# Residual-input prefetch for the FFN tail, and how that tail interleaves with the last attention units

A Trainium2 kernel in Tile, reviewed for correctness before it was run.

## The reference

~~~python
import numpy as np
import jax
import jax.numpy as jnp
def _softmax(x, axis=-1):
    return jax.nn.softmax(x, axis=axis)
def _gelu(x):
    return jax.nn.gelu(x, approximate=True)
def _silu(x):
    return jax.nn.silu(x)
def _sigmoid(x):
    return jax.nn.sigmoid(x)
def _layernorm(x, axis=-1, eps=1e-05):
    m = jnp.mean(x, axis=axis, keepdims=True)
    v = jnp.var(x, axis=axis, keepdims=True)
    return (x - m) / jnp.sqrt(v + eps)
def _scatter_add(tgt, idx, src, axis=0):
    return tgt.at[idx].add(src)
def _segment_sum(src, seg, n):
    return jax.ops.segment_sum(src, seg, n)
kernel_name = 'mk_seq_preln_d1_jaxref_r8_0c1830'
def setup_inputs(seed: int=0):
    np.random.seed(seed)
    _w = jnp.asarray
    def _L0_attn_setup():
        import jax, jax.numpy as jnp
        import numpy as np
        D, B, L, E, H, F = (6, 4, 256, 128, 16, 512)
        DH = E // H
        DECAY = 16.0
        CSCALE = 1.0
        EPS = 1e-05
        def _ln(x, w, b):
            m = jnp.mean(x, axis=-1, keepdims=True)
            v = jnp.mean(jnp.square(x - m), axis=-1, keepdims=True)
            return (x - m) * jax.lax.rsqrt(v + EPS) * w + b
        key = jax.random.key(seed)
        ks = jax.random.split(key, 10)
        s = 0.02
        f32 = jnp.float32
        return {'x': jax.random.normal(ks[0], (B, L, E), f32), 'Wq': jax.random.normal(ks[1], (D, E, E), f32) * s, 'Wk': jax.random.normal(ks[2], (D, E, E), f32) * s, 'bq': jnp.zeros((D, E), f32), 'bk': jnp.zeros((D, E), f32), 'ln1_w': jnp.ones((D, E), f32), 'ln1_b': jnp.zeros((D, E), f32), 'ln2_w': jnp.ones((D, E), f32), 'ln2_b': jnp.zeros((D, E), f32), 'ln3_w': jnp.ones((D, E), f32), 'ln3_b': jnp.zeros((D, E), f32), 'W1': jax.random.normal(ks[3], (D, F, E), f32) * s, 'b1': jnp.zeros((D, F), f32), 'W2': jax.random.normal(ks[4], (D, E, F), f32) * s, 'b2': jnp.zeros((D, E), f32)}
    _L0_attn_in = _L0_attn_setup()
    def _L0_ffn_setup():
        import jax, jax.numpy as jnp
        import numpy as np
        D_IN, D_HID = (128, 512)
        def _ternary(key, shape):
            return jax.random.randint(key, shape, -1, 2).astype(jnp.float32)
        def _tlin(x, w, s):
            return jnp.einsum('bsi,oi->bso', x, w) * s
        key = jax.random.key(seed)
        ks = jax.random.split(key, 12)
        inv = lambda fan: 1.0 / np.sqrt(fan).astype(np.float32)
        return {'x': jax.random.normal(ks[0], (4, 256, D_IN), dtype=jnp.float32), 'w1_w': _ternary(ks[1], (D_HID, D_IN)), 'w1_s': jax.random.uniform(ks[2], (D_HID,), dtype=jnp.float32) * inv(D_IN), 'w2_w': _ternary(ks[3], (D_HID, D_IN)), 'w2_s': jax.random.uniform(ks[4], (D_HID,), dtype=jnp.float32) * inv(D_IN), 'h1_w': _ternary(ks[5], (D_HID, D_HID)), 'h1_s': jax.random.uniform(ks[6], (D_HID,), dtype=jnp.float32) * inv(D_HID), 'h2_w': _ternary(ks[7], (D_HID, D_HID)), 'h2_s': jax.random.uniform(ks[8], (D_HID,), dtype=jnp.float32) * inv(D_HID), 'w3_w': _ternary(ks[9], (D_IN, D_HID)), 'w3_s': jax.random.uniform(ks[10], (D_IN,), dtype=jnp.float32) * inv(D_HID)}
    _L0_ffn_in = _L0_ffn_setup()
    _d = {'L0_attn_x': _L0_attn_in['x'], 'L0_attn_Wq': _L0_attn_in['Wq'], 'L0_attn_Wk': _L0_attn_in['Wk'], 'L0_attn_bq': _L0_attn_in['bq'], 'L0_attn_bk': _L0_attn_in['bk'], 'L0_attn_ln1_w': _L0_attn_in['ln1_w'], 'L0_attn_ln1_b': _L0_attn_in['ln1_b'], 'L0_attn_ln2_w': _L0_attn_in['ln2_w'], 'L0_attn_ln2_b': _L0_attn_in['ln2_b'], 'L0_attn_ln3_w': _L0_attn_in['ln3_w'], 'L0_attn_ln3_b': _L0_attn_in['ln3_b'], 'L0_attn_W1': _L0_attn_in['W1'], 'L0_attn_b1': _L0_attn_in['b1'], 'L0_attn_W2': _L0_attn_in['W2'], 'L0_attn_b2': _L0_attn_in['b2'], 'L0_ffn_w1_w': _L0_ffn_in['w1_w'], 'L0_ffn_w1_s': _L0_ffn_in['w1_s'], 'L0_ffn_w2_w': _L0_ffn_in['w2_w'], 'L0_ffn_w2_s': _L0_ffn_in['w2_s'], 'L0_ffn_h1_w': _L0_ffn_in['h1_w'], 'L0_ffn_h1_s': _L0_ffn_in['h1_s'], 'L0_ffn_h2_w': _L0_ffn_in['h2_w'], 'L0_ffn_h2_s': _L0_ffn_in['h2_s'], 'L0_ffn_w3_w': _L0_ffn_in['w3_w'], 'L0_ffn_w3_s': _L0_ffn_in['w3_s']}
    _x0 = _d['L0_attn_x']
    _d['L0_attn_x'] = jax.random.normal(jax.random.fold_in(jax.random.key(seed), 1), (8, 512, 128), dtype=_x0.dtype)
    del _x0
    return _d
def reference(L0_attn_x, L0_attn_Wq, L0_attn_Wk, L0_attn_bq, L0_attn_bk, L0_attn_ln1_w, L0_attn_ln1_b, L0_attn_ln2_w, L0_attn_ln2_b, L0_attn_ln3_w, L0_attn_ln3_b, L0_attn_W1, L0_attn_b1, L0_attn_W2, L0_attn_b2, L0_ffn_w1_w, L0_ffn_w1_s, L0_ffn_w2_w, L0_ffn_w2_s, L0_ffn_h1_w, L0_ffn_h1_s, L0_ffn_h2_w, L0_ffn_h2_s, L0_ffn_w3_w, L0_ffn_w3_s):
    def _L0_attn_ref(x, Wq, Wk, bq, bk, ln1_w, ln1_b, ln2_w, ln2_b, ln3_w, ln3_b, W1, b1, W2, b2):
        import jax, jax.numpy as jnp
        import numpy as np
        D, B, L, E, H, F = (6, 4, 256, 128, 16, 512)
        DH = E // H
        DECAY = 16.0
        CSCALE = 1.0
        EPS = 1e-05
        def _ln(x, w, b):
            m = jnp.mean(x, axis=-1, keepdims=True)
            v = jnp.mean(jnp.square(x - m), axis=-1, keepdims=True)
            return (x - m) * jax.lax.rsqrt(v + EPS) * w + b
        seq = x.shape[1]
        pos = jnp.arange(seq)
        rel = jnp.exp(-jnp.abs(pos[:, None] - pos[None, :]).astype(x.dtype) / DECAY)
        inv_sqrt_d = 1.0 / np.sqrt(DH)
        def layer(h, p):
            wq, wk, bq_, bk_, l1w, l1b, l2w, l2b, l3w, l3b, w1, b1_, w2, b2_ = p
            bh, sl, _ = h.shape
            q = (h @ wq.T + bq_).reshape(bh, sl, H, DH)
            k = (h @ wk.T + bk_).reshape(bh, sl, H, DH)
            scores = jnp.einsum('blhd,bmhd->bhlm', q, k) * inv_sqrt_d
            w_avg = jax.nn.softmax(scores, axis=-1).mean(axis=1)
            new_w = jax.nn.softmax(CSCALE * w_avg + rel[None], axis=-1)
            sa = jnp.einsum('blm,bme->ble', new_w, h)
            h1 = _ln(h + sa, l1w, l1b)
            h2 = _ln(h1, l2w, l2b)
            ff = jax.nn.relu(h2 @ w1.T + b1_) @ w2.T + b2_
            return (_ln(h2 + ff, l3w, l3b), None)
        out, _ = jax.lax.scan(layer, x, (Wq, Wk, bq, bk, ln1_w, ln1_b, ln2_w, ln2_b, ln3_w, ln3_b, W1, b1, W2, b2))
        return out
    def _L0_ffn_ref(x, w1_w, w1_s, w2_w, w2_s, h1_w, h1_s, h2_w, h2_s, w3_w, w3_s):
        import jax, jax.numpy as jnp
        import numpy as np
        D_IN, D_HID = (128, 512)
        def _ternary(key, shape):
            return jax.random.randint(key, shape, -1, 2).astype(jnp.float32)
        def _tlin(x, w, s):
            return jnp.einsum('bsi,oi->bso', x, w) * s
        h = jax.nn.silu(_tlin(x, w1_w, w1_s)) * _tlin(x, w2_w, w2_s)
        h = jax.nn.gelu(_tlin(h, h1_w, h1_s), approximate=False)
        h = jax.nn.gelu(_tlin(h, h2_w, h2_s), approximate=False)
        return _tlin(h, w3_w, w3_s)
    x = L0_attn_x
    x = x + _L0_attn_ref(_layernorm(x, axis=-1), L0_attn_Wq, L0_attn_Wk, L0_attn_bq, L0_attn_bk, L0_attn_ln1_w, L0_attn_ln1_b, L0_attn_ln2_w, L0_attn_ln2_b, L0_attn_ln3_w, L0_attn_ln3_b, L0_attn_W1, L0_attn_b1, L0_attn_W2, L0_attn_b2)
    x = x + _L0_ffn_ref(_layernorm(x, axis=-1), L0_ffn_w1_w, L0_ffn_w1_s, L0_ffn_w2_w, L0_ffn_w2_s, L0_ffn_h1_w, L0_ffn_h1_s, L0_ffn_h2_w, L0_ffn_h2_s, L0_ffn_w3_w, L0_ffn_w3_s)
    return x
_drawn_inputs = setup_inputs
def setup_inputs(seed=0):
    import zlib
    import numpy as np
    out = dict(_drawn_inputs(seed))
    spreads = {'L0_attn_bq': (0.0, 0.1),
     'L0_attn_bk': (0.0, 0.1),
     'L0_attn_ln1_w': (1.0, 0.2),
     'L0_attn_ln1_b': (0.0, 0.1),
     'L0_attn_ln2_w': (1.0, 0.2),
     'L0_attn_ln2_b': (0.0, 0.1),
     'L0_attn_ln3_w': (1.0, 0.2),
     'L0_attn_ln3_b': (0.0, 0.1),
     'L0_attn_b1': (0.0, 0.1),
     'L0_attn_b2': (0.0, 0.1)}
    factors = {}
    for name, (base, spread) in spreads.items():
        noise = np.random.default_rng([zlib.crc32(name.encode()), seed]).standard_normal(out[name].shape)
        drawn = base * np.exp(spread * noise) if base else spread * noise
        out[name] = jnp.asarray(drawn.astype(out[name].dtype))
    for name, factor in factors.items():
        out[name] = (out[name] * factor).astype(out[name].dtype)
    return out
~~~

## The kernel before

This version deadlocked:

~~~text
DeadlockException: Deadlock detected!
Tile x_out3_35469 (needed by I-35470, InstDMACopy from kernel.py::81) is waiting for a slot of tag 'x' of pool 'state' (bufs=2); all of that tag's slots are held by x_out1_35124, x_out2_35305.
Tile v_2_35407 (needed by I-35421, InstTensorTensor from kernel.py::149) is waiting for a slot of tag 'u' of pool 'work' (bufs=1); all of that tag's slots are held by u_5_7_35355.
If the tiles on a line above must be live at the same time, raise bufs= for their tag or give some of them another tag.
  line 606, in kernel: with tile.TileContext(nc) as tc:
~~~

~~~python
import math
from contextlib import ExitStack
import concourse.bass as bass
import concourse.tile as tile
from concourse import mybir
from concourse.masks import make_identity
from concourse._compat import with_exitstack
F32 = mybir.dt.float32
F32R = mybir.dt.float32r
I32 = mybir.dt.int32
AF = mybir.ActivationFunctionType
ALU = mybir.AluOpType
AX = mybir.AxisListType
PSUM = bass.MemoryType.PSUM
P = 128
H = 16
STRIPS = 4
PER_STRIP = H // STRIPS
QB = 32
DECAY = 16.0
EPS = 1e-5
LOW12 = -(1 << 12)
ROWS = ["ln1_w", "ln1_b", "ln2_w", "ln2_b", "ln3_w", "ln3_b", "b2"]
@with_exitstack
def attn_stack_then_ffn(ctx: ExitStack, tc: tile.TileContext, a: dict, out: bass.AP):
    nc = tc.nc
    ctx.enter_context(tc.manual_schedule())
    x = a["x"]
    B, L, E = x.shape
    D = a["bq_col"].shape[1]
    F = a["w1t"].shape[2]
    HID = a["f_w1t"].shape[1]
    assert E == P and L == 512
    LC = L // P
    FC = F // P
    HC = HID // P
    NB = P // QB
    ISD = 1.0 / math.sqrt(E // H)
    EW = E + 4
    const = ctx.enter_context(tc.tile_pool(name="const", bufs=1))
    wts = ctx.enter_context(tc.tile_pool(name="wts", bufs=1))
    state = ctx.enter_context(tc.tile_pool(name="state", bufs=1))
    proj = ctx.enter_context(tc.tile_pool(name="proj", bufs=2))
    epool = ctx.enter_context(tc.tile_pool(name="e", bufs=5))
    work = ctx.enter_context(tc.tile_pool(name="work", bufs=2))
    small = ctx.enter_context(tc.tile_pool(name="small", bufs=6))
    ps_big = ctx.enter_context(tc.tile_pool(name="ps_big", bufs=6, space=PSUM))
    ps_fix = ctx.enter_context(tc.tile_pool(name="ps_fix", bufs=1, space=PSUM))
    ps_one = ctx.enter_context(tc.tile_pool(name="ps_one", bufs=1, space=PSUM))
    ident = const.tile([P, P], F32, name="ident")
    make_identity(nc, ident)
    one_head = const.tile([P, PER_STRIP], F32, name="one_head")
    nc.vector.tensor_reduce(
        one_head, ident.rearrange("p (i j d) -> p j i d", i=STRIPS, j=PER_STRIP), AX.XY, ALU.add
    )
    mask = const.tile([P, PER_STRIP, QB], F32, name="mask")
    nc.vector.tensor_copy(mask, one_head.unsqueeze(2).to_broadcast([P, PER_STRIP, QB]))
    pick = const.tile([P, QB], F32, name="pick")
    nc.vector.tensor_reduce(
        pick, ident.rearrange("p (j l) -> p l j", j=PER_STRIP), AX.X, ALU.add
    )
    neg_half = const.tile([P, LC], F32, name="neg_half")
    nc.vector.memset(neg_half, -0.5)
    eps = const.tile([P, LC], F32, name="eps")
    nc.vector.memset(eps, EPS)
    decay = const.tile([P, 2 * LC - 1, P], F32, name="decay")
    nc.gpsimd.iota(
        decay, pattern=[[P, 2 * LC - 1], [-1, P]], base=-(LC - 1) * P, channel_multiplier=1,
        allow_small_or_imprecise_dtypes=True,
    )
    nc.scalar.activation(decay, decay, AF.Abs)
    nc.scalar.activation(decay, decay, AF.Exp, scale=-1.0 / DECAY)
    nc.scalar.activation(decay, decay, AF.Exp)
    hs = []
    for b in range(B):
        hs.append(state.tile([P, LC, EW], F32, tag=f"h{b}", name=f"h{b}"))
        nc.vector.memset(hs[b][:, :, E : E + 1], 1.0)
    x_in = {}
    def load_x(b, n):
        t = state.tile([P, LC, E], F32, tag="x", name=f"x_{n}", bufs=2)
        nc.sync.dma_start(t, x[b].rearrange("(c p) e -> p c e", p=P))
        return t
    for b in range(2):
        x_in[b] = load_x(b, f"in{b}")
    lay = {}
    def load_layer(d):
        qk = wts.tile([P, 2, E], F32, tag="wqk", name=f"wqk_{d}", bufs=2)
        nc.sync.dma_start(qk, a["wqk"][d].rearrange("t e o -> e t o"))
        w1 = wts.tile([P, F], F32, tag="w1", name=f"w1_{d}", bufs=2)
        nc.sync.dma_start(w1, a["w1t"][d])
        w2 = wts.tile([P, FC, E], F32, tag="w2", name=f"w2_{d}", bufs=2)
        nc.sync.dma_start(w2, a["w2t"][d].rearrange("(c p) e -> p c e", p=P))
        r = wts.tile([P, len(ROWS), E], F32, tag="rows", name=f"rows_{d}", bufs=2)
        nc.sync.dma_start(
            r.rearrange("p k e -> p (k e)"),
            a["rows"][d].rearrange("k e -> (k e)").partition_broadcast(P),
        )
        rows = {name: r[:, k, :] for k, name in enumerate(ROWS)}
        b2s = wts.tile([P, E], F32, tag="b2s", name=f"b2s_{d}", bufs=2)
        nc.gpsimd.tensor_tensor(b2s, rows["ln2_b"], rows["b2"], ALU.add)
        rows["b2s"] = b2s
        lay[d] = (qk, w1, w2, rows)
    cols = {}
    for name, shape in (
        ("bq_col", [P, D]), ("bk_col", [P, D]), ("b1_col", [P, D * FC]),
        ("ln2w_col", [P, D]), ("ln2b_col", [P, D]), ("f_w1s_col", [P, HC]),
        ("f_w2s_col", [P, HC]), ("f_h1s_col", [P, HC]), ("f_h2s_col", [P, HC]),
    ):
        cols[name] = wts.tile(shape, F32, tag=name, name=name)
        nc.scalar.dma_start(cols[name], a[name])
    load_layer(0)
    fw1 = wts.tile([P, HID], F32, name="fw1")
    fw2 = wts.tile([P, HID], F32, name="fw2")
    fh1 = wts.tile([P, HC, HID], F32, name="fh1")
    fh2 = wts.tile([P, HC, HID], F32, name="fh2")
    fw3 = wts.tile([P, HC, E], F32, name="fw3")
    fw3s = wts.tile([P, E], F32, name="fw3s")
    def load_ffn():
        nc.sync.dma_start(fw1, a["f_w1t"])
        nc.sync.dma_start(fw2, a["f_w2t"])
        nc.sync.dma_start(fh1, a["f_h1t"].rearrange("(c p) o -> p c o", p=P))
        nc.sync.dma_start(fh2, a["f_h2t"].rearrange("(c p) o -> p c o", p=P))
        nc.sync.dma_start(fw3, a["f_w3t"].rearrange("(c p) o -> p c o", p=P))
        nc.sync.dma_start(fw3s, a["f_w3s"].partition_broadcast(P))
    bqs = wts.tile([P, D], F32, name="bqs")
    nc.vector.tensor_scalar_mul(bqs, cols["bq_col"], ISD)
    acc = ps_fix.tile([P, L], F32, name="acc")
    def one(shape, n):
        return ps_one.tile(shape, F32, tag="one", name=n)
    def ring(shape, n):
        return ps_big.tile(shape, F32, tag="big", name=n)
    def row(t):
        return t.unsqueeze(1).to_broadcast([P, LC, E])
    class Norm:
        def __init__(self, src, dst, n):
            self.src, self.dst = src, dst
            self.st = small.tile([P, LC, 6], F32, tag="st", name=f"st_{n}")
            self.mv = small.tile([P, LC, 2], F32, tag="mv", name=f"mv_{n}")
            self.rs = small.tile([P, LC], F32, tag="rs", name=f"rs_{n}")
        def stats(self, lo, hi):
            for c in range(lo, hi):
                nc.vector.bn_stats(self.st[:, c, :], self.src[:, c, :])
        def aggregate(self):
            for c in range(LC):
                nc.vector.bn_aggr(self.mv[:, c, :], self.st[:, c, :])
            nc.gpsimd.tensor_tensor(self.rs, self.mv[:, :, 1], eps, ALU.add)
            nc.gpsimd.tensor_tensor(self.rs, self.rs, neg_half, ALU.pow)
        def centre(self):
            nc.gpsimd.tensor_tensor(
                self.dst, self.src, self.mv[:, :, 0:1].to_broadcast([P, LC, E]), ALU.subtract
            )
        def scale(self):
            nc.gpsimd.tensor_tensor(
                self.dst, self.dst, self.rs.unsqueeze(2).to_broadcast([P, LC, E]), ALU.mult
            )
    def transpose(pt, src):
        for c in range(LC):
            nc.tensor.transpose(pt[:, c * P : (c + 1) * P], src[:, c, :], ident)
    def transposed(src, n):
        pt = one([P, L], f"pt_{n}")
        transpose(pt, src)
        return pt
    units = [(d, b) for d in range(D) for b in range(B)]
    U = len(units)
    PAIRS = LC * STRIPS * 2
    class Unit:
        def __init__(self, u):
            self.u = u
            self.d, self.b = units[u]
            self.n = f"{self.d}_{self.b}"
            self.h = hs[self.b]
            self.stacks = {}
        def norm_in(self):
            self.ln = Norm(x_in.pop(self.b), self.h[:, :, 0:E], f"in{self.b}")
        def turn_h(self, pt):
            transpose(pt, self.h[:, :, 0:E])
            self.hT = work.tile([P, L], F32, tag="hT", name=f"hT_{self.n}", bufs=1)
            return lambda: nc.scalar.copy(self.hT, pt)
        def project_k(self):
            d = self.d
            pk = one([P, L], f"pk_{self.n}")
            self.kT = work.tile([P, L], F32, tag="kT", name=f"kT_{self.n}", bufs=1)
            nc.tensor.matmul(pk, lay[d][0][:, 1, :], self.hT, start=True, stop=True)
            return lambda: nc.scalar.activation(
                self.kT, pk, AF.Identity, bias=cols["bk_col"][:, d : d + 1]
            )
        def project_q(self):
            d = self.d
            pq = one([P, L], f"pq_{self.n}")
            self.qT = work.tile([P, L], F32, tag="qT", name=f"qT_{self.n}", bufs=1)
            nc.tensor.matmul(pq, lay[d][0][:, 0, :], self.hT, start=True, stop=True)
            return lambda: nc.scalar.activation(
                self.qT, pq, AF.Identity, bias=bqs[:, d : d + 1], scale=ISD
            )
        def split(self, t, w):
            hi = work.tile([P, L], F32, tag=f"hi{w}", name=f"hi{w}_{self.n}", bufs=1)
            lo = work.tile([P, L], F32, tag=f"lo{w}", name=f"lo{w}_{self.n}", bufs=1)
            nc.vector.tensor_scalar(hi.bitcast(I32), t.bitcast(I32), LOW12, None, ALU.bitwise_and)
            nc.gpsimd.tensor_tensor(lo, t, hi, ALU.subtract)
            return hi, lo
        def split_k(self):
            self.kparts = self.split(self.kT, "k")
        def split_q(self):
            self.qparts = self.split(self.qT, "q")
        def stack_k(self):
            self.ks = proj.tile([P, STRIPS, L], F32, tag="ks", name=f"ks_{self.n}")
            for c in range(4):
                for i in range(STRIPS):
                    nc.sync.dma_start(
                        self.ks[32 * c : 32 * c + 32, i, :],
                        self.kparts[c % 2][32 * i : 32 * i + 32, :],
                    )
        def mask_q(self, two, k, lc):
            key = two, k
            if lc == 2 * two:
                self.stacks[key] = work.tile(
                    [P, 2, NB, PER_STRIP, QB], F32, tag=f"m{k}", name=f"m{k}_{self.n}_{two}", bufs=1
                )
            m = self.stacks[key]
            part = self.qparts[k][:, lc * P : (lc + 1) * P].rearrange("p (n l) -> p n l", l=QB)
            nc.gpsimd.tensor_tensor(
                m[:, lc - 2 * two],
                part.unsqueeze(2).to_broadcast([P, NB, PER_STRIP, QB]),
                mask.unsqueeze(1).to_broadcast([P, NB, PER_STRIP, QB]),
                ALU.mult,
            )
        def stack_q(self, two, k):
            if k == 0:
                self.stacks[two] = proj.tile(
                    [P, STRIPS, 2, NB * P], F32, tag="qs", name=f"qs_{self.n}_{two}"
                )
            m = self.stacks.pop((two, k))
            for c in (2 * k, 2 * k + 1):
                for i in range(STRIPS):
                    nc.sync.dma_start(
                        self.stacks[two][32 * c : 32 * c + 32, i].rearrange("p a q -> p (a q)"),
                        m[32 * i : 32 * i + 32].rearrange("p a n j l -> p (a n j l)"),
                    )
        def norm_a(self):
            self.ln = Norm(self.z1, self.z1, f"a{self.n}")
        def affine_a(self, k):
            rows = lay[self.d][3]
            if k == 0:
                nc.gpsimd.tensor_tensor(self.z1, self.z1, row(rows["ln1_w"]), ALU.mult)
            else:
                nc.gpsimd.tensor_tensor(self.z1, self.z1, row(rows["ln1_b"]), ALU.add)
        def norm_b(self):
            self.v = work.tile([P, LC, E], F32, tag="u", name=f"u_{self.n}", bufs=1)
            self.ln = Norm(self.z1, self.v, f"b{self.n}")
        def affine_b(self, k):
            rows = lay[self.d][3]
            if k == 0:
                self.z3 = work.tile([P, LC, E], F32, tag="z3", name=f"z3_{self.n}")
                nc.gpsimd.tensor_tensor(self.z3, self.v, row(rows["ln2_w"]), ALU.mult)
            else:
                nc.gpsimd.tensor_tensor(self.z3, self.z3, row(rows["b2s"]), ALU.add)
        def turn_u(self, pt):
            transpose(pt, self.v)
            self.uT = work.tile([P, L], F32, tag="uT", name=f"uT_{self.n}", bufs=1)
            d = self.d
            return lambda: nc.scalar.activation(
                self.uT, pt, AF.Identity,
                bias=cols["ln2b_col"][:, d : d + 1], scale=cols["ln2w_col"][:, d : d + 1],
            )
        def hidden(self, f):
            w1 = lay[self.d][1]
            if f == 0:
                self.g = work.tile([P, FC, L], F32, tag="g", name=f"g_{self.n}", bufs=1)
            pf = one([P, L], f"pf_{self.n}_{f}")
            nc.tensor.matmul(pf, w1[:, f * P : (f + 1) * P], self.uT, start=True, stop=True)
            k = self.d * FC + f
            return lambda: nc.scalar.activation(
                self.g[:, f, :], pf, AF.Relu, bias=cols["b1_col"][:, k : k + 1]
            )
        def mlp_out(self, half):
            w2 = lay[self.d][2]
            self.py = one([P, 2, E], f"py_{self.n}_{half}")
            for k in range(2):
                c = 2 * half + k
                for f in range(FC):
                    nc.tensor.matmul(
                        self.py[:, k, :], self.g[:, f, c * P : (c + 1) * P], w2[:, f, :],
                        start=(f == 0), stop=(f == FC - 1),
                    )
        def mlp_add(self, half):
            part = self.z3[:, 2 * half : 2 * half + 2, :]
            nc.vector.tensor_tensor(part, self.py, part, ALU.add)
        def norm_c(self):
            self.ln = Norm(self.z3, self.z3, f"c{self.n}")
        def affine_c(self, k):
            rows = lay[self.d][3]
            if k == 0:
                nc.gpsimd.tensor_tensor(self.z3, self.z3, row(rows["ln3_w"]), ALU.mult)
            else:
                nc.gpsimd.tensor_tensor(self.h[:, :, 0:E], self.z3, row(rows["ln3_b"]), ALU.add)
    class Group:
        def __init__(self, unit, lc, turn):
            self.unit, self.lc, self.turn = unit, lc, turn
            self.n = f"{unit.n}_{lc}_{turn}"
            self.e = epool.tile([P, NB, L], F32, tag="e", name=f"e_{self.n}")
            self.zs = small.tile([P, NB], F32, tag="zs", name=f"zs_{self.n}")
        def scores(self, half):
            un, i = self.unit, self.turn
            qs = un.stacks[self.lc // 2][:, i, self.lc % 2, :]
            ps, top = [], []
            for s in range(2):
                nb = 2 * half + s
                ps.append(ring([P, L], f"ps_{self.n}_{nb}"))
                top.append(small.tile([P, 1], F32, tag="top", name=f"top_{self.n}_{nb}", bufs=12))
                nc.tensor.matmul(
                    ps[s],
                    qs[:, nb * P : (nb + 1) * P].bitcast(F32R),
                    un.ks[:, i, :].bitcast(F32R),
                    start=True, stop=True,
                )
            def peak():
                for s in range(2):
                    nc.vector.tensor_reduce(top[s], ps[s], AX.X, ALU.max, negate=True)
            def exps():
                for s in range(2):
                    nb = 2 * half + s
                    nc.scalar.activation(
                        self.e[:, nb, :], ps[s], AF.Exp, bias=top[s],
                        accum_out=self.zs[:, nb : nb + 1],
                    )
            return peak, exps
        def weights(self):
            r = small.tile([P, NB], F32, tag="r", name=f"r_{self.n}")
            nc.vector.reciprocal(r, self.zs)
            self.rp = small.tile([P, NB, QB], F32, tag="rp", name=f"rp_{self.n}", bufs=6)
            nc.gpsimd.tensor_tensor(
                self.rp,
                pick.unsqueeze(1).to_broadcast([P, NB, QB]),
                r.unsqueeze(2).to_broadcast([P, NB, QB]),
                ALU.mult,
            )
        def gather(self):
            for nb in range(NB):
                nc.tensor.matmul(
                    acc[nb * QB : (nb + 1) * QB, :], self.rp[:, nb, :], self.e[:, nb, :],
                    start=(self.turn == 0), stop=(self.turn == STRIPS - 1),
                )
        def mix_exp(self):
            self.w = work.tile([P, LC, P], F32, tag="w", name=f"w_{self.n}", bufs=1)
            nc.scalar.activation(
                self.w.rearrange("p c l -> p (c l)"), acc, AF.Exp, scale=1.0 / H
            )
        def mix_turn(self):
            self.pt = transposed(self.w, f"w{self.n}")
        def mix_decay(self):
            lc = self.lc
            self.wT = work.tile([P, LC, P], F32, tag="wT", name=f"wT_{self.n}")
            nc.vector.tensor_tensor(
                self.wT.rearrange("p c l -> p (c l)"), self.pt,
                decay[:, LC - 1 - lc : 2 * LC - 1 - lc, :].rearrange("p c l -> p (c l)"), ALU.mult,
            )
        def mix_values(self):
            self.po = one([P, E + 1], f"po_{self.n}")
            for c in range(LC):
                nc.tensor.matmul(
                    self.po, self.wT[:, c, :], self.unit.h[:, c, 0 : E + 1],
                    start=(c == 0), stop=(c == LC - 1),
                )
        def mix_end(self):
            un, lc = self.unit, self.lc
            rw = small.tile([P, 1], F32, tag="rw", name=f"rw_{self.n}")
            nc.vector.reciprocal(rw, self.po[:, E : E + 1])
            nc.vector.scalar_tensor_tensor(
                un.z1[:, lc, :], self.po[:, 0:E], rw, un.h[:, lc, 0:E], ALU.mult, ALU.add
            )
    PE_, DVE_, ACT_, RING_ = range(4)
    later = {}
    def at(step, place, fn):
        later.setdefault((step, place), []).append(fn)
    def first(step, place, fn):
        later.setdefault((step, place), []).insert(0, fn)
    def pending(step, place):
        for fn in later.pop((step, place), ()):
            fn()
    obj = [Unit(u) for u in range(U)]
    def matmuls(step, fn):
        at(step, PE_, lambda: at(step, ACT_, fn()))
    def norm_steps(base, un, make, s0, s1, s2, s3, s4):
        at(base + s0, DVE_, lambda: (make(), un.ln.stats(0, 2)))
        at(base + s1, DVE_, lambda: un.ln.stats(2, LC))
        at(base + s2, DVE_, lambda: un.ln.aggregate())
        at(base + s3, DVE_, lambda: un.ln.centre())
        at(base + s4, DVE_, lambda: un.ln.scale())
    def plan_turns(u):
        def run():
            rest = []
            if 0 <= u + 2 < U:
                rest.append(obj[u + 2].turn_h(ring([P, L], f"pt_h{u + 2}")))
            if 0 <= u - 1 < U:
                rest.append(obj[u - 1].turn_u(ring([P, L], f"pt_u{u - 1}")))
            return lambda: [fn() for fn in rest]
        at(u * PAIRS + PAIRS - 1, RING_, run)
    def plan_before(un):
        t = un.u * PAIRS
        if un.d == 0:
            norm_steps(t - 2 * PAIRS, un, un.norm_in, 9, 14, 26, 28, 29)
        s = t - PAIRS
        matmuls(s + 3, un.project_k)
        matmuls(s + 5, un.project_q)
        at(s + 5, DVE_, un.split_k)
        at(s + 8, DVE_, un.split_q)
        at(s + 6, DVE_, un.stack_k)
        for k, lc, step in ((0, 0, 18), (0, 1, 19), (1, 0, 20), (1, 1, 21)):
            at(s + step, DVE_, lambda k=k, lc=lc: un.mask_q(0, k, lc))
            at(t + 2 * k + lc, DVE_, lambda k=k, lc=lc: un.mask_q(1, k, 2 + lc))
        for k, step in ((0, 19), (1, 21)):
            at(s + step, DVE_, lambda k=k: un.stack_q(0, k))
            at(t + 2 * k + 1, DVE_, lambda k=k: un.stack_q(1, k))
    def plan_after(un):
        s = (un.u + 1) * PAIRS
        norm_steps(s, un, un.norm_a, 11, 12, 13, 14, 15)
        at(s + 16, DVE_, lambda: un.affine_a(0))
        at(s + 17, DVE_, lambda: un.affine_a(1))
        norm_steps(s, un, un.norm_b, 19, 20, 22, 23, 24)
        at(s + 25, DVE_, lambda: un.affine_b(0))
        at(s + 26, DVE_, lambda: un.affine_b(1))
        s += PAIRS
        for f, step in enumerate((11, 13, 19, 21)):
            matmuls(s + step, lambda f=f: un.hidden(f))
        for half, step in enumerate((27, 29)):
            at(s + step, PE_, lambda half=half: un.mlp_out(half))
            at(s + step, DVE_, lambda half=half: un.mlp_add(half))
        norm_steps(s, un, un.norm_c, 28, 30, PAIRS, PAIRS + 9, PAIRS + 10)
        at(s + PAIRS + 11, DVE_, lambda: un.affine_c(0))
        at(s + PAIRS + 12, DVE_, lambda: un.affine_c(1))
    def plan_group(pair, gr, s):
        first(s + 2, DVE_, gr.weights)
        pair.append(gr)
        if len(pair) == 2:
            two = tuple(pair)
            pair.clear()
            first(s + 5, PE_, lambda: [x.gather() for x in two])
        if gr.turn == STRIPS - 1:
            at(s + 6, ACT_, gr.mix_exp)
            at(s + 8, PE_, gr.mix_turn)
            at(s + 8, DVE_, gr.mix_decay)
            at(s + 10, PE_, gr.mix_values)
            at(s + 10, DVE_, gr.mix_end)
    def step_rest(s):
        pending(s, PE_)
        pending(s, DVE_)
        pending(s, ACT_)
    def step_ring(s):
        for fn in later.pop((s, RING_), ()):
            fn()()
    for s in range(-2 * PAIRS, 0):
        if s % PAIRS == 0:
            u = s // PAIRS + 2
            plan_before(obj[u])
            plan_turns(u - 2)
        step_rest(s)
        step_ring(s)
    pair = []
    for u, un in enumerate(obj):
        un.z1 = work.tile([P, LC, E], F32, tag="z1", name=f"z1_{un.n}")
        if u + 2 < B:
            x_in[u + 2] = load_x(u + 2, f"in{u + 2}")
        if un.b == 4 and un.d + 1 < D:
            load_layer(un.d + 1)
        if u == U - B:
            load_ffn()
            xs = {0: load_x(0, "out0")}
        if u + 2 < U:
            plan_before(obj[u + 2])
        plan_turns(u)
        plan_after(un)
        for pr in range(PAIRS):
            s = u * PAIRS + pr
            lc, turn, half = pr // 8, (pr // 2) % STRIPS, pr % 2
            if half == 0:
                gr = Group(un, lc, turn)
            peak, exps = gr.scores(half)
            if half == 1:
                plan_group(pair, gr, s)
            pending(s, PE_)
            peak()
            pending(s, DVE_)
            pending(s, ACT_)
            exps()
            step_ring(s)
    plan_turns(U)
    ready = {}
    left = iter(sorted({s for s, _ in later}))
    def finish(upto):
        for s in left:
            step_rest(s)
            step_ring(s)
            if s >= upto:
                return
    def gated_in(b):
        xb = xs.pop(b)
        nc.gpsimd.tensor_tensor(xb, xb, hs[b][:, :, 0:E], ALU.add)
        v = work.tile([P, LC, E], F32, tag="u", name=f"v_{b}", bufs=1)
        ln = Norm(xb, v, f"f{b}")
        ln.stats(0, LC)
        ln.aggregate()
        ln.centre()
        ln.scale()
        yield
        vT = work.tile([P, L], F32, tag="hT", name=f"vT_{b}", bufs=1)
        pt = transposed(v, f"v{b}")
        nc.scalar.copy(vT, pt)
        ready[b] = (xb, vT)
        if b + 1 < B:
            xs[b + 1] = load_x(b + 1, f"out{b + 1}")
    def gated(b):
        xb, vT = ready.pop(b)
        ahead = gated_in(b + 1) if b + 1 < B else iter(())
        gg = epool.tile([P, HC, L], F32, tag="e", name=f"fg_{b}")
        for o in range(HC):
            sl = slice(o * P, (o + 1) * P)
            p1, p2 = ring([P, L], f"p1_{b}_{o}"), ring([P, L], f"p2_{b}_{o}")
            nc.tensor.matmul(p1, fw1[:, sl], vT, start=True, stop=True)
            nc.tensor.matmul(p2, fw2[:, sl], vT, start=True, stop=True)
            sil = work.tile([P, L], F32, tag="wT", name=f"sil_{b}_{o}")
            nc.scalar.activation(sil, p1, AF.Silu, scale=cols["f_w1s_col"][:, o : o + 1])
            nc.vector.scalar_tensor_tensor(
                gg[:, o, :], p2, cols["f_w2s_col"][:, o : o + 1], sil, ALU.mult, ALU.mult
            )
            yield
        for wt, sc, nm in ((fh1, "f_h1s_col", "h1"), (fh2, "f_h2s_col", "h2")):
            g2 = epool.tile([P, HC, L], F32, tag="e", name=f"{nm}_{b}")
            for o in range(HC):
                ph = ring([P, L], f"p{nm}_{b}_{o}")
                for c in range(HC):
                    nc.tensor.matmul(
                        ph, wt[:, c, o * P : (o + 1) * P], gg[:, c, :],
                        start=(c == 0), stop=(c == HC - 1),
                    )
                nc.scalar.activation(g2[:, o, :], ph, AF.Gelu, scale=cols[sc][:, o : o + 1])
                if (nm, o) in (("h1", HC - 1), ("h2", HC - 1)):
                    next(ahead, None)
                yield
            gg = g2
        po = ring([P, LC, E], f"fo_{b}")
        for c in range(LC):
            for k in range(HC):
                nc.tensor.matmul(
                    po[:, c, :], gg[:, k, c * P : (c + 1) * P], fw3[:, k, :],
                    start=(k == 0), stop=(k == HC - 1),
                )
        y = work.tile([P, LC, E], F32, tag="z1", name=f"y_{b}")
        nc.vector.tensor_tensor(y, po, fw3s.unsqueeze(1).to_broadcast([P, LC, E]), ALU.mult)
        nc.gpsimd.tensor_tensor(y, y, xb, ALU.add)
        nc.sync.dma_start(out[b].rearrange("(c p) e -> p c e", p=P), y)
    for _ in gated_in(0):
        pass
    for b in range(B):
        for _ in gated(b):
            if b < B - 3:
                for s in left:
                    step_rest(s)
                    step_ring(s)
                    break
        if b == B - 4:
            finish(1 << 30)
def _laid_out(inputs):
    import numpy as np
    A = {k: np.asarray(v) for k, v in inputs.items()}
    def col(v):
        return v.reshape(-1, P).T
    n = "L0_attn_"
    f = "L0_ffn_"
    got = {
        "x": A[n + "x"],
        "wqk": np.stack([A[n + "Wq"].transpose(0, 2, 1), A[n + "Wk"].transpose(0, 2, 1)], 1),
        "w1t": A[n + "W1"].transpose(0, 2, 1),
        "w2t": A[n + "W2"].transpose(0, 2, 1),
        "bq_col": col(A[n + "bq"]),
        "bk_col": col(A[n + "bk"]),
        "b1_col": col(A[n + "b1"]),
        "ln2w_col": col(A[n + "ln2_w"]),
        "ln2b_col": col(A[n + "ln2_b"]),
        "f_w1t": A[f + "w1_w"].T,
        "f_w2t": A[f + "w2_w"].T,
        "f_h1t": A[f + "h1_w"].T,
        "f_h2t": A[f + "h2_w"].T,
        "f_w3t": A[f + "w3_w"].T,
        "f_w1s_col": col(A[f + "w1_s"]),
        "f_w2s_col": col(A[f + "w2_s"]),
        "f_h1s_col": col(A[f + "h1_s"]),
        "f_h2s_col": col(A[f + "h2_s"]),
        "f_w3s": A[f + "w3_s"],
    }
    got["rows"] = np.stack([A[n + r] for r in ROWS], 1)
    return {k: np.ascontiguousarray(v) for k, v in got.items()}
def kernel(**inputs):
    import numpy as np
    import concourse.bacc as bacc
    from concourse.bass_utils import run_bass_kernel_spmd
    nc = bacc.Bacc("TRN2", target_bir_lowering=False, num_devices=1)
    laid = _laid_out(inputs)
    arrays, args = {}, {}
    for name, v in laid.items():
        arrays[f"in_{name}"] = v
        args[name] = nc.dram_tensor(
            f"in_{name}", v.shape, mybir.dt.from_np(v.dtype), kind="ExternalInput"
        ).ap()
    shape = laid["x"].shape
    out = nc.dram_tensor("out_0", shape, mybir.dt.float32, kind="ExternalOutput").ap()
    with tile.TileContext(nc) as tc:
        attn_stack_then_ffn(tc, args, out)
    r = run_bass_kernel_spmd(nc, [arrays], core_ids=[0])
    return r.results[0]["out_0"]
~~~

## The change

After the attention layers, the tail adds the saved input to the attention result, normalises it, runs the gated FFN per batch and stores the output. The input tiles share two slots of tag `x`. The change loads the first two batches when the last layer starts, then loads batch `b + 2` at the end of `gated(b)`, right after the last read of batch `b`'s tile. Each load then asks only for a slot that has just been given up, while leftover steps of the last attention units still fill the gaps in the FFN.

~~~diff
--- before.py
+++ after.py
@@ -463,9 +463,9 @@
         if un.b == 4 and un.d + 1 < D:
             load_layer(un.d + 1)
         if u == U - B:
             load_ffn()
-            xs = {0: load_x(0, "out0")}
+            xs = {b: load_x(b, f"out{b}") for b in range(2)}
         if u + 2 < U:
             plan_before(obj[u + 2])
         plan_turns(u)
         plan_after(un)
@@ -505,10 +505,8 @@
         vT = work.tile([P, L], F32, tag="hT", name=f"vT_{b}", bufs=1)
         pt = transposed(v, f"v{b}")
         nc.scalar.copy(vT, pt)
         ready[b] = (xb, vT)
-        if b + 1 < B:
-            xs[b + 1] = load_x(b + 1, f"out{b + 1}")
     def gated(b):
         xb, vT = ready.pop(b)
         ahead = gated_in(b + 1) if b + 1 < B else iter(())
         gg = epool.tile([P, HC, L], F32, tag="e", name=f"fg_{b}")
@@ -547,8 +545,10 @@
         y = work.tile([P, LC, E], F32, tag="z1", name=f"y_{b}")
         nc.vector.tensor_tensor(y, po, fw3s.unsqueeze(1).to_broadcast([P, LC, E]), ALU.mult)
         nc.gpsimd.tensor_tensor(y, y, xb, ALU.add)
         nc.sync.dma_start(out[b].rearrange("(c p) e -> p c e", p=P), y)
+        if b + 2 < B:
+            xs[b + 2] = load_x(b + 2, f"out{b + 2}")
     for _ in gated_in(0):
         pass
     for b in range(B):
         for _ in gated(b):
~~~

## The check

The check is the build for the chip, then a run in the instruction-level simulator with its race detector on. The run must end, and the outputs must be finite and agree with the reference within bounds. The ways it can end:

A. it passes
B. a data race: two accesses to the same memory (SBUF, PSUM or DRAM) that nothing orders, a PSUM bank conflict among them
C. a semaphore race: a wait that different increments can meet, or an increment or clear that is not ordered with a wait and can change what the wait sees
D. deadlock or hang: instructions wait on each other for ever, whether the build finds the cycle, the simulator stops, or the run times out
E. NaN or inf turns up in an output or on the way
F. wrong values: finite, but they differ from the reference by more than the check allows
G. a read of memory that was never written or still holds another tile's data, or an access out of bounds
H. the build refuses the kernel: no space, an operand or instruction that the hardware rules do not allow, or a check of the builder such as low-precision accumulation
I. the chip stops the program with an error

## The review, before the run

**Tag `x` (bufs=2), the edited part.** `x_out0` and `x_out1` are loaded at `u == U - B`, long after the last `x_in` was normalised. `x_out2` is requested after `gated(0)` emits `nc.gpsimd.tensor_tensor(y, y, xb, ALU.add)`, the last read of `x_out0`. `gated_in(b + 1)` pops a key that was loaded at the end of `gated(b - 1)` or at the start, so no KeyError. This tag is safe.

**Tag `u` (bufs=1), the least trusted place.** Two kinds of tile share it: `self.v` of `norm_b` and `v` of `gated_in`. The earlier report named two waits, and the second was `v_2` waiting for `u_5_7`. The edit does not touch that tag, so the tail has to be counted.

PAIRS is 32 and U is 48, so leftover steps start at 1536; write t = step − 1536.
- Unit 45 leaves `norm_c` and its affine at t = 0, 9–12.
- The last group leaves t = 1, 4, 5, 7, 9.
- Unit 46 leaves its MLP and `norm_c`: 11, 13, 19, 21, 27–30, 32, 41–44.
- Unit 47, which is `5_7`, has `norm_a` and its affine at 11–17, and `norm_b` at 19, 20, 22, 23, 24. Its `affine_b` is at 25, 26 and its `turn_u` at t = 31 through `plan_turns(U)`.

The sorted distinct steps begin 0, 1, 4, 5, 7, 9, 10, 11, 12, 13, 14, 15, 16, 17, 19, 20, 21, 22, 23, 24.

Each `gated(b)` yields 12 times, and each yield runs one step while b < 5. The first `next(ahead, None)` comes just before the eighth yield.
- In `gated(0)`, seven steps have run by then, so `v_1` is written before `u_5_7` exists. `v_0` follows `u_5_6`, whose `turn_u` ran at step 1535. Both are safe.
- In `gated(1)`, 12 + 7 = 19 steps have run. The nineteenth is t = 23, `centre` of `norm_b`, which is the first write of `u_5_7`.

`gated_in(2)` now emits its own `centre` into `v_2`. That write needs the only slot of `u`. `u_5_7` still has accesses to come in program order:
- `scale` at t = 24 and `affine_b(0)` at t = 25, both on GpSimd behind the `v_2` centre;
- the `turn_u` transposes at t = 31, on PE behind the transposes of `v_2`, which are emitted after 23 steps.

The kernel enters `tc.manual_schedule()`, and the earlier report fits engines that keep their emitted order. GpSimd therefore waits at the `v_2` centre for a release that needs GpSimd work queued behind it. PE order closes a second cycle.

**Was the `x` wait the cause or a symptom?** Old `x_out3` waited for `x_out1`, whose last read is the closing add of `gated(1)`. That add sits on GpSimd behind the stuck `v_2` centre. No remaining attention step needs a sync DMA, so the queue blocked on `x_out3` held back nothing that `u_5_7` needed. Fixing it removes one line of the report and leaves the cycle.

**Other tags.**
- `z1` (bufs=2): `y_0` follows `z1_5_6`, which is finished; `y_1` comes after t = 23, the last read of `z1_5_7`. Safe.
- `hT`: unit 47's projections are over before `vT_0`. Safe.
- Safe.
- PSUM `one` and `big`: each tile is drained close to its matmul. No new hazard seen.
- `hs[b]` is final before each `gated_in(b)`: batches 0–4 are done in the main loop, 5 by t = 12, 6 by t = 44, and 7 by t = 76, which runs in `gated(3)`.
- Shapes, dtypes and numerics are untouched by the edit; the previous version traced as far as slot allocation.

The build should stop on `v_2` against `u_5_7`.

Chances: A 2%, B 0.5%, C 0.3%, D 96%, E 0.2%, F 0.4%, G 0.2%, H 0.3%, I 0.1%.
Forecast: D.

## The result

The version deadlocked.

~~~text
DeadlockException: Deadlock detected!
Tile v_2_35407 (needed by I-35421, InstTensorTensor from kernel.py::149) is waiting for a slot of tag 'u' of pool 'work' (bufs=1); all of that tag's slots are held by u_5_7_35355.
If the tiles on a line above must be live at the same time, raise bufs= for their tag or give some of them another tag.
  line 606, in kernel: with tile.TileContext(nc) as tc:
~~~

## The repair

A later version passed the same check. Against the failing version:

~~~diff
--- before.py
+++ after.py
@@ -495,7 +495,7 @@
     def gated_in(b):
         xb = xs.pop(b)
         nc.gpsimd.tensor_tensor(xb, xb, hs[b][:, :, 0:E], ALU.add)
-        v = work.tile([P, LC, E], F32, tag="u", name=f"v_{b}", bufs=1)
+        v = work.tile([P, LC, E], F32, tag="m0", name=f"v_{b}", bufs=1)
         ln = Norm(xb, v, f"f{b}")
         ln.stats(0, LC)
         ln.aggregate()
~~~

## Why

Tag `u` of pool `work` has one slot, `bufs=1`, and two kinds of tile use it. One is `self.v`, made in `norm_b` for each attention unit. The other is `v`, made in `gated_in` for each batch of the tail: `v = work.tile([P, LC, E], F32, tag="u", name=f"v_{b}", bufs=1)`. The tail runs leftover attention steps between pieces of FFN work, so the two kinds can meet.

**Position of the holder.** Leftover steps begin at 48 × 32 = 1536; t counts from there. Unit 47 (`5_7`) has `norm_b` at t = 19, 20, 22, 23, 24, and its first write to the tile is `centre` at t = 23. The distinct leftover steps run 0, 1, 4, 5, 7, 9, 10, 11, 12, 13, 14, 15, 16, 17, 19, 20, 21, 22, 23, so t = 23 is the nineteenth. Each `gated(b)` yields 12 times and each yield runs one step while b < 5. The nineteenth step falls on the seventh yield of `gated(1)`.

**Position of the waiter.** After that yield, before the eighth, `next(ahead, None)` runs the first half of `gated_in(2)`, whose `centre` is the first write of `v_2`. In code order `u_5_7` therefore takes the slot first and `v_2` asks next.

**The cycle.** The slot is released only after every access to `u_5_7`. Still to come are `scale` (t = 24) and `affine_b(0)` (t = 25) on GpSimd, and `turn_u` (t = 31) on TensorE. The GpSimd ones are emitted behind the `v_2` centre on the same engine, so in emitted order they cannot run until it does, and it waits for them. TensorE closes a second cycle. The transposes of `v_2` come after 23 leftover steps and `turn_u` is the 27th, so `turn_u` queues behind transposes that need `v_2`. Either cycle suffices for the message.

**What the edit did.** It moved only the loads of tag `x`. The `x_out3` line left the report; the `v_2` line came back with the same tile and instruction numbers. The old `x_out3` load waited for the last read of `x_out1`, an add on GpSimd behind the stuck centre, so by the code it was a consequence.

**The repair.** Its one changed line gives `v` the tag `m0`. That tag's last attention tile is written by `mask_q(1, 0, ...)` of unit 47 at steps 1504 and 1505 and read last by `stack_q(1, 0)` at 1505, before the tail. Each `v_b` is transposed before `v_{b+1}` is first written, so one slot serves all of them. The mask tile holds 1024 floats per partition against 512 for `v`, so the tag needs no more space. `u_5_7` then competes only with `u_5_6`, whose last read is at step 1535. This removes the cycle, and the passing run shows it is enough. Raising `bufs` for `u` to 2 would by the same count also separate the two tiles (not run; whether the space exists is not shown).

**Not settled.** That the engines keep emitted order under `manual_schedule()` is inferred from the report. Which of the two cycles the tool met is not shown. Neither is whether the old `x` loads would pass with the new tag (not run).

## On a chip

The build stops, so no program reaches a chip. The same order with the same wait would hang there too: the Trainium skill's page "PSUM — Partial Sum Buffer" says the GpSimd queue is strict FIFO, and its page "Debugging Trainium Hangs" lists unsatisfiable waits as a cause of hangs. No chip run is shown.

## The review in hindsight

The review was right, and the deciding step was to leave the edited tag and count the other line of the earlier report: "The edit does not touch that tag, so the tail has to be counted." It listed the leftover steps, matched them to yields ("In `gated(1)`, 12 + 7 = 19 steps have run") and found that the nineteenth is the first write of `u_5_7`, directly before the first write of `v_2`.

It then checked which accesses of the holder lay behind the waiter on the same engine, and found both the GpSimd and the TensorE cycle. Its reading of the `x` wait as a consequence agrees with the result, in which that line disappears and the other stays. Its one untested premise, engines that keep emitted order, was stated as an inference from the earlier report.

## What to carry to other kernels

When a deadlock report lists several waits, find which of them close a cycle and which merely stand behind one; clearing a blocked follower leaves the deadlock in place. When two streams of work that share a one-slot tag are interleaved, list every first write and later access of that tag in emitted order, and look for a first write that comes between another tile's first write and its remaining accesses, whether those are queued behind it on the same engine or behind work on another engine that needs the new tile. A tag whose last use lies before the interleaving starts is a candidate to host the second stream's tile; check that its slot is at least as large, so that no extra space is needed, and that the second stream's own tiles do not overlap in it.
